# A change to a kernel

A Trainium2 kernel in raw Bass. Each change is traced through the code before it is run; then its result is given, and at the end why.

## The inputs

From the reference program:

~~~python
kernel_name = 'mk_conv_attn_hybrid_d4_conv_nchw128_r4_6cc230'
~~~

The reference program's inputs, by name, type and shape:

~~~text
x: float32 [32, 32, 16, 16]
L0_conv_g: float32 [32]
L0_conv_w_qkv: float32 [384, 32]
L0_conv_mem_kv: float32 [2, 4, 32, 4]
L0_conv_w_out: float32 [32, 128]
L0_conv_b_out: float32 [32]
L1_conv_weight_comp: float32 [32, 169]
L1_conv_kpe: float32 [1, 1, 51, 51]
L2_attn_v_matrix: float32 [4, 8, 1, 32, 32]
L2_attn_q_matrix: float32 [4, 8, 1, 32, 32]
L2_ffn_router_w: float32 [32, 8]
L2_ffn_router_b: float32 [8]
L2_ffn_expert_w: float32 [8, 32, 32]
L2_ffn_expert_b: float32 [8, 32]
L3_attn_Wq: float32 [32, 32]
L3_attn_bq: float32 [32]
L3_attn_Wk: float32 [32, 32]
L3_attn_bk: float32 [32]
L3_attn_Wv: float32 [32, 32]
L3_attn_bv: float32 [32]
L3_attn_Wu: float32 [32, 64]
L3_attn_bu: float32 [64]
L3_attn_pos_w: float32 [1023]
L3_attn_ln_gamma: float32 [64]
L3_attn_ln_beta: float32 [64]
L3_attn_Wf: float32 [64, 32]
L3_attn_bf: float32 [32]
L3_ffn_ffn_w1: float32 [33, 19, 32, 128]
L3_ffn_ffn_b1: float32 [33, 19, 128]
L3_ffn_ffn_w2: float32 [33, 19, 128, 32]
L3_ffn_ffn_b2: float32 [33, 19, 32]
L3_ffn_wq: float32 [33, 19, 32, 32]
L3_ffn_wk: float32 [33, 19, 32, 32]
L3_ffn_wv: float32 [33, 19, 32, 32]
L3_ffn_wo: float32 [33, 19, 32, 32]
L3_ffn_attn_mask: bool [33, 19]
L3_ffn_ffn_mask: bool [33, 19]
~~~

## The kernel

This version passes the check below. Parts that the changes do not touch are left out, as marked.

~~~python
import concourse.bass as bass
import numpy as np
from concourse import mybir
from contextlib import ExitStack
F32 = mybir.dt.float32
BF16 = mybir.dt.bfloat16
I32 = mybir.dt.int32
ALU = mybir.AluOpType
ACT = mybir.ActivationFunctionType
AXX = mybir.AxisListType.X
B, C, H, W = 32, 32, 16, 16
N = H * W
J, G = 4, 8
S = N // 128
COLS = G * N
CH = 512
NCH = COLS // CH
# ... lines 18 to 38 left out
        mm = pe.matmul(m.ps[32 * q:32 * q + 32, bank, 0:NQ], m.gather[:, g, :],
                       sq[:, g * N + q * NQ:g * N + (q + 1) * NQ], start=first, stop=final)
# ... lines 41 to 47 left out
    for bank, g0, g1 in SPREAD_SETS:
# ... lines 49 to 55 left out
    bank, g0, g1 = SPREAD_SETS[k // BANKS_FREE]
    at = (2 * k - g0) * NQ
# ... lines 58 to 60 left out
def keep_busy(pe, m, bank, n, what=None):
# ... lines 62 to 75 left out
    ps = m.ps
# ... lines 77 to 144 left out
def linear_attention(nc, m, sem, d):
    ps = m.ps
# ... lines 147 to 199 left out
    def rows_of(j):
        return slice(32 * j, 32 * j + 32)
# ... lines 202 to 223 left out
    with nc.Block() as block:
        @block.tensor
        def _(pe):
# ... lines 227 to 238 left out
            def key_maxima(w):
# ... lines 240 to 242 left out
                pe.matmul(ps[:, j, :], m.wqkv[rows_of(j), 128:256], xn[rows_of(j), g * N:(g + 2) * N],
                          start=True, stop=True).then_inc(kproj_ready, 1)
            def value_round(r):
                if r:
                    pe.wait_ge(v_copied, RND * r)
                for i in range(RND):
                    for j in range(J):
                        mm = pe.matmul(ps[:, 4 + j, i * 128:(i + 1) * 128], xn[rows_of(j), tokens(RND * r + i)],
                                       m.wvo[rows_of(j), :], start=True, stop=True)
                mm.then_inc(v_ready, 1)
            def key_round(r):
                if r:
                    pe.wait_ge(kexp_done, 2 * r)
                for i in range(RND):
                    u = RND * r + i
                    for j in range(J):
                        o = ps[:, 4 + j, i * 128:(i + 1) * 128]
                        pe.matmul(o, m.lsel[rows_of(j), u // S, :], m.kmrow[rows_of(j), :], start=True, stop=False)
                    for j in range(J):
                        o = ps[:, 4 + j, i * 128:(i + 1) * 128]
                        mm = pe.matmul(o, xn[rows_of(j), tokens(u)], m.wqkv[rows_of(j), 128:256],
                                       start=False, stop=True)
                mm.then_inc(k_ready, 1)
            def query_round(r):
                if r:
                    pe.wait_ge(qsub_done, RND * r)
                for i in range(RND):
                    for j in range(J):
                        mm = pe.matmul(ps[:, j, i * 128:(i + 1) * 128], xn[rows_of(j), tokens(RND * r + i)],
                                       m.wqkv[rows_of(j), 0:128], start=True, stop=True)
# ... lines 273 to 282 left out
            def context(first, end):
                for bank, b0, b1 in W2_BANKS:
                    for b in range(max(first, b0), min(end, b1)):
                        g, j = divmod(b, J)
                        for s in range(S):
                            u = S * g + s
                            for h in range(HEADS):
                                mm = pe.matmul(ps[rows_of(h), bank, (b - b0) * 33:(b - b0 + 1) * 33],
                                               ek[:, u, j, rows_of(h)], m.vtok1[u][:, j, h, :],
# ... lines 292 to 319 left out
            for h in range(HEADS):
                mm = pe.matmul(ps[rows_of(h), 6, 0:33], m.kemt[:, rows_of(h)], m.memvo[:, h, :],
# ... lines 322 to 346 left out
            for k in range(NCH):
                wait_copied(pe, 4 * k + 2)
                wait_copied(pe, 4 * k + 3)
                for h in range(2):
                    for j in range(J):
                        g = 2 * k + h
                        mm = pe.matmul(ps[rows_of(j), k, h * N:(h + 1) * N], m.w2[:, g * J + j, :],
# ... lines 354 to 456 left out
        def _(act):
# ... lines 458 to 465 left out
            def copy_values(u):
                i = u % RND
                act.activation(m.vtok1[u][:, :, :, 0:C],
                               ps[:, 4:8, i * 128:(i + 1) * 128].rearrange("p j (h c) -> p j h c", h=HEADS),
                               ACT.Copy).then_inc(v_copied, 1)
# ... lines 471 to 480 left out
            for r in range(NCH):
                act.wait_ge(v_ready, r + 1)
                for i in range(RND):
                    copy_values(RND * r + i)
# ... lines 485 to 572 left out
    ps = m.ps
# ... lines 574 to 606 left out
        bank = 4 if ci == LAST and s == 1 else (4 + ci) % 8
# ... lines 608 to 737 left out
def linear_transformer(nc, m, sem):
    ps = m.ps
# ... lines 740 to 748 left out
    m_ready = sem("lt_m_ready")
# ... lines 750 to 765 left out
        at = ps[group(j), first:first + J, 0:QS * 128].rearrange("p b (q r) -> p b q r", q=QS)
# ... lines 767 to 778 left out
    with nc.Block() as block:
        @block.tensor
        def _(pe):
# ... lines 782 to 804 left out
            for L in range(LAYERS):
# ... lines 806 to 824 left out
                mm.then_inc(m_ready, 1)
                if L < LAYERS - 1:
# ... lines 827 to 838 left out
                    elif L == 1:
# ... lines 840 to 858 left out
        def _(dve):
            mine = (2, 3)
            def keep(out, at, sem_):
                dve.tensor_copy(out, at).then_inc(sem_, 1)
            norm.dve(dve)
            for hf in range(2):
                dve.wait_ge(g_ready, hf + 1)
                for j in mine:
                    keep(*first_gram(j, hf), g_kept)
            for L in range(LAYERS):
                dve.wait_ge(p_ready, L + 1)
                keep(*low_or_high(0, 1), p_low)
                keep(*low_or_high(1, 1), p_high)
                dve.wait_ge(m_ready, L + 1)
# ... lines 873 to 878 left out
                if L < LAYERS - 1:
                    dve.wait_ge(r_ready, L + 1)
                    for j in mine:
                        keep(blocks(m.rc, j), on_diagonal(j, 0), r_kept)
                    dve.wait_ge(g_ready, L + 3)
                    for j in mine:
                        keep(blocks(m.gram, j), on_diagonal(j, 0), g_kept)
                    if L > 0:
                        dve.wait_ge(v_ready, L + 1)
                        for j in mine:
                            keep(blocks((m.wi, m.wc)[L - 1], j), on_diagonal(j, 4), v_kept)
            dve.wait_ge(zeroed, 1)
            dve.wait_ge(w_ready, 1)
            for j in mine:
                keep(m.wbd[group(j), :, group(j)].rearrange("p (q c) d -> p c q d", q=QS), on_diagonal(j, 0), w_kept)
# ... lines 894 to 898 left out
        def _(act):
            mine = (0, 1)
            def keep(out, at, sem_):
                act.activation(out, at, ACT.Copy).then_inc(sem_, 1)
# ... lines 903 to 906 left out
            for hf in range(2):
                act.wait_ge(g_ready, hf + 1)
                for j in mine:
                    keep(*first_gram(j, hf), g_kept)
            for L in range(LAYERS):
                act.wait_ge(p_ready, L + 1)
                keep(*low_or_high(0, 0), p_low)
                keep(*low_or_high(1, 0), p_high)
                act.wait_ge(m_ready, L + 1)
# ... lines 916 to 921 left out
                if L < LAYERS - 1:
                    act.wait_ge(r_ready, L + 1)
                    for j in mine:
                        keep(blocks(m.rc, j), on_diagonal(j, 0), r_kept)
                    act.wait_ge(g_ready, L + 3)
                    for j in mine:
                        keep(blocks(m.gram, j), on_diagonal(j, 0), g_kept)
                    act.wait_ge(v_ready, L + 1)
                    if L == 0:
                        keep(m.wc[:, :].rearrange("p (q i d) -> p i q d", q=QS, i=J),
                             ps[:, 4:8, 0:QS * 32].rearrange("p i (q d) -> p i q d", q=QS), v_kept)
                    else:
                        for j in mine:
                            keep(blocks((m.wi, m.wc)[L - 1], j), on_diagonal(j, 4), v_kept)
            act.wait_ge(zeroed, 1)
            act.wait_ge(w_ready, 1)
            for j in mine:
                keep(m.wbd[group(j), :, group(j)].rearrange("p (q c) d -> p c q d", q=QS), on_diagonal(j, 0), w_kept)
def mixture_of_experts(nc, m, sem):
    ps = m.ps
# ... lines 942 to 946 left out
    exp_done = sem("me_exp_done")
# ... lines 948 to 964 left out
    with nc.Block() as block:
# ... lines 966 to 1027 left out
        def _(dve):
# ... lines 1029 to 1036 left out
            def choose_experts(half):
# ... lines 1038 to 1058 left out
                dve.wait_ge(exp_done, half + 1)
# ... lines 1060 to 1087 left out
        def _(act):
            norm.act(act)
            for half in range(2):
                act.wait_ge(differences, half + 1)
                act.activation(lots(m.elg, half), lots(m.lg, half), ACT.Exp).then_inc(exp_done, 1)
# ... lines 1093 to 1101 left out
def squared_attention(nc, m, sem):
    ps = m.ps
    z = m.z
    vm = m.vm
    vtok = m.tmpA
# ... lines 1107 to 1121 left out
    pv_ready = sem("sa_pv_ready")
# ... lines 1123 to 1128 left out
    def rows_of(j):
        return slice(32 * j, 32 * j + 32)
# ... lines 1131 to 1133 left out
    with nc.Block() as block:
        @block.tensor
        def _(pe):
# ... lines 1137 to 1150 left out
            def scores(u0):
# ... lines 1152 to 1159 left out
                for s in range(S):
                    at = g * N + s * 128
                    for u in (u0, u0 + 1):
                        for k in range(2):
                            rows = rows_of(2 * order[u][2] + k)
# ... lines 1165 to 1168 left out
            def position(g, s):
# ... lines 1170 to 1173 left out
                pe.matmul(ps[:, 6 + g % 2, N:2 * N], vtok[:, (2 * g + s) * 128:(2 * g + s + 1) * 128],
                          m.relt[:, s, :], start=(s == 0), stop=(s == S - 1))
            def values(u0):
                g, h, _ = order[u0]
                if u0 % UG == 0:
                    if g == 0:
                        pe.wait_ge(v_biased, NCH)
                        for s in range(S):
                            position(0, s)
                    pe.wait_ge(v_spread, AH if g < 2 else 2 * AH)
                pe.wait_ge(act_done, u0 // 2 + 1)
                for s in range(S):
                    at = 0 if s == 0 else N
                    for k in range(2):
                        for u in (u0, u0 + 1):
                            j = 2 * order[u][2] + k
                            mm = pe.matmul(ps[rows_of(j), 6 + g % 2, s * 128:N], vm[:, (2 * g + s) * J + j, h, :],
                                           m.att[:, u % SLOTS, k, at:at + N - s * 128],
                                           start=(h == 0 and s == 0), stop=(h == AH - 1 and s == S - 1))
                            if k == 1 and s == S - 1:
                                mm.then_inc(pv_ready, 1)
                if g + 1 < G and u0 % UG >= UG - 2 * S:
                    position(g + 1, u0 % UG // 2 - S)
            for u in range(0, NU + LAG, 2):
# ... lines 1198 to 1202 left out
                if u >= LAG:
                    values(u - LAG)
        @block.vector
        def _(dve):
# ... lines 1207 to 1212 left out
            def copy_out(g):
                dve.wait_ge(pv_ready, UG * (g + 1))
# ... lines 1215 to 1219 left out
            for k in range(NCH):
                dve.wait_ge(v_ready, k + 1)
                dve.tensor_tensor(vtok[:, k * CH:(k + 1) * CH].rearrange("p (a d) -> p a d", d=32),
                                  ps[:, NCH + k, :].rearrange("p (a d) -> p a d", d=32),
                                  m.bv[:, None, :].broadcast_to([128, 16, 32]), ALU.add).then_inc(v_biased, 1)
            for u in range(NU):
                dve.wait_ge(scores_ready, u + 1)
                if u >= SLOTS:
                    dve.wait_ge(pv_ready, u - SLOTS + 1)
# ... lines 1229 to 1241 left out
        def _(act):
# ... lines 1243 to 1249 left out
            def silu_values(k):
                c = slice(k * CH, (k + 1) * CH)
                act.wait_ge(v_biased, k + 1)
                act.activation(vtok[:, c], vtok[:, c], ACT.Silu).then_inc(v_done, 1)
# ... lines 1254 to 1259 left out
            def spread_values(first, end):
                act.wait_ge(v_done, end)
                t = slice(4 * J * first, 4 * J * end)
                for h in range(AH):
                    c = slice(AHD * h, AHD * (h + 1))
                    act.activation(vm[:, t, h, c], vtok[:, first * CH:end * CH].rearrange("p (t d) -> p t d", d=32)[:, :, c],
# ... lines 1266 to 1295 left out
    both = ((1, m.pa), (0, m.sa))
# ... lines 1297 to 1314 left out
        for w, (i, part) in enumerate(both):
            for k in range(NCH):
                c = slice(k * CH, (k + 1) * CH)
                dve.wait_ge(norm.shifted, 2 * k + i + 1)
                dve.wait_ge(u_ready, NCH * w + k + 1)
                dve.scalar_tensor_tensor(part[:, c], ps[:, 4 * w + k, :], m.bu[:, i:i + 1], part[:, c],
                                         ALU.add, ALU.mult).then_inc(gated, 1)
        for k in range(NCH):
            c = slice(k * CH, (k + 1) * CH)
            dve.tensor_tensor(m.x[:, c], m.x[:, c], z[:, c], ALU.add).then_inc(summed, 1)
        for k in range(NCH):
            c = slice(k * CH, (k + 1) * CH)
            dve.wait_ge(relu_done, k + 1)
            dve.wait_ge(summed, k + 1)
            dve.tensor_tensor(m.x[:, c], m.x[:, c], m.tmpB[:, c], ALU.add).then_inc(summed, 1)
        last_norm.dve(dve, first)
    def run_act(act):
        norm.act(act)
        for k in range(NCH):
            act.wait_ge(f_ready, k + 1)
            act.activation(m.tmpB[:, k * CH:(k + 1) * CH], ps[:, k, :], ACT.Relu,
                           bias=m.bf[:, 0:1]).then_inc(relu_done, 1)
        last_norm.act(act)
    gate = Mem()
    gate.pe, gate.dve, gate.act, gate.done = run_pe, run_dve, run_act, last_norm.done
    m.gate = gate
def next_codes(dve, m, made, prod, n=0):
    dve.scalar_tensor_tensor(prod, m.codes[:, :, :], m.lim[:, 0:1], m.codes[:, :, :],
                             ALU.is_le, ALU.mult).then_inc(made, 1)
    dve.wait_ge(made, n + 1)
    dve.tensor_reduce(m.nextcode[:, :], prod.rearrange("a s o -> a o s"), AXX, ALU.max).then_inc(made, 1)
    dve.wait_ge(made, n + 2)
    dve.scalar_tensor_tensor(m.nextcode[:, :], m.revop[:, :], float(SPAN), m.nextcode[:, :],
                             ALU.mult, ALU.add).then_inc(made, 1)
    dve.wait_ge(made, n + 3)
    return n + 3
def routed_blocks(nc, m, sem):
    ps = m.ps
# ... lines 1353 to 1359 stand in the diff
    ut, vtok = m.tmpA, m.tmpB
    go = {e: sem("rb_go_" + e) for e in ("sp", "pe", "act", "pool", "dve")}
    tables = sem("rb_tables")
    zeroed = sem("rb_zeroed")
    ctl = sem("rb_ctl")
    cleared = sem("rb_cleared")
    added = sem("rb_added")
    NLOAD = 3
    PE_TURNS = 4
    NAMES = ("loaded", "up_loaded", "matrices", "mats_ready", "mats_masked", "u_ready", "u_copied", "vt_ready",
             "vt_copied", "s_ready", "max_done", "parts", "m_ready", "m_copied", "st_ready", "exp_done", "pv_ready",
             "y_kept", "halves_added", "sums_ready", "sums_turned", "sums_inverted", "inv_done", "y_made", "y_last",
             "z1_ready", "relu_a", "relu_v", "z2_ready",
             "z2_copied", "first_up", "first_relu", "first_ready", "first_read", "through")
    finished = sem("rb_finished")
    stored = sem("rb_stored")
    RELU_A, RELU_V = (0, 1, 2, 4, 6), (3, 5, 7)
    sets = []
    for p in range(2):
        sets.append({name: sem(f"rb{p}_{name}") for name in NAMES})
    def rows_of(j):
        return slice(32 * j, 32 * j + 32)
    def pair(h):
        return (2, 3) if h == 0 else (0, 1)
    def scored(g, h):
        return 2 * g + h + 1
    def state(eng, name, regs, p):
        eng.wait_ge(go[name], 1)
        eng.reg_load(regs, m.state[0:1, 4 * p:4 * p + 3])
        eng.sem_clear(go[name])
    def running(eng, regs):
        return eng.snap(regs[0]) < NB
    def in_turns(eng, regs, body, turns=2, first=0):
        def others(i):
            with eng.If(running(eng, regs)):
                body((first + i) % 2)
                if i + 1 < turns:
# ... lines 1397 to 1411 left out
    with nc.Block() as block:
# ... lines 1413 to 1430 left out
                sp.dma_start(m.w2f[p], row(m.d_w2)[0]).then_inc(sg["loaded"], 16)
                sp.dma_start(m.b2[:, p:p + 1], row(m.d_b2).broadcast_to([J, C, 1])).then_inc(sg["loaded"], 16)
                state(sp, "sp", regs, 1 - p)
            state(sp, "sp", regs, 0)
            in_turns(sp, regs, body)
            for k in range(NCH):
                sp.wait_ge(added, k + 1)
                sp.dma_start(m.d_out.rearrange("(g j) c n -> (j c) g n", j=J)[:, 2 * k:2 * k + 2, :],
                             m.x[:, k * CH:(k + 1) * CH].rearrange("p (g n) -> p g n", g=2)).then_inc(stored, 16)
            sp.wait_ge(stored, 16 * NCH)
        @block.tensor
        def _(pe):
            regs = registers(pe, "pe")
            def body(p, leading=False):
                sg, old = sets[p], sets[1 - p]
                def scores(g, j, half):
                    cols = slice(g * N, (g + 1) * N)
                    at = g * N + half * 128
                    return pe.matmul(ps[:, j, half * N:(half + 1) * N], ut[rows_of(j), at:at + 128], h[rows_of(j), cols],
                                     start=True, stop=True)
                def shift(g, j):
                    v = J * g + j
                    if v >= 3:
                        pe.wait_ge(sg["exp_done"], v - 2)
                    return pe.matmul(ps[:, turned_bank(g, j), :].rearrange("p (t n) -> p t n", t=S),
                                     m.sel[rows_of(j), g, :], m.mrow[rows_of(j), g % 2, None, :].broadcast_to([32, S, N]),
                                     start=True, stop=False)
                def turned(g, j, t):
                    at = g * N + t * 128
                    mm = pe.matmul(ps[:, turned_bank(g, j), t * N:(t + 1) * N], h[rows_of(j), at:at + 128],
                                   ut[rows_of(j), g * N:(g + 1) * N], start=False, stop=(t == S - 1))
                    if t == S - 1:
                        mm.then_inc(sg["st_ready"], 1)
                def pair_scores(g, h_):
                    for half in range(S):
                        for j in pair(h_):
                            mm = scores(g, j, half)
# ... lines 1468 to 1475 stand in the diff
                    mm.then_inc(sg["m_ready"], 1)
                def pair_turned(g, i):
                    a, b = 2 * i, 2 * i + 1
                    if i == 0:
                        pe.wait_ge(sg["m_copied"], g + 1)
                    shift(g, a)
                    shift(g, b)
                    ahead = g + 2 < G
                    if ahead:
                        pe.wait_ge(sg["max_done"], scored(g + 1, i))
                    for t in range(S):
                        if ahead:
                            for j in pair(i):
                                mm = scores(g + 2, j, t)
                            if t == S - 1:
                                mm.then_inc(sg["s_ready"], 1)
                        turned(g, a, t)
# ... lines 1493 to 1517 stand in the diff
                    pe.wait_ge(old["z2_copied"], k + 1)
                    pe.matmul(ps[:, bank, :], m.sabd[:, :], h[:, k * CH:(k + 1) * CH],
                              start=True, stop=True).then_inc(sg["u_ready"], 1)
                def token_values(q, bank):
                    for i in range(4):
                        t = 4 * q + i
                        mm = pe.matmul(ps[:, bank, i * 128:(i + 1) * 128], h[:, t * 128:(t + 1) * 128], m.vobd[:, :],
                                       start=True, stop=True)
                    mm.then_inc(sg["vt_ready"], 1)
                def matrices(q):
                    pe.wait_ge(sets[q]["matrices"], 16)
                    for i, (a, b) in enumerate(((0, 1), (2, 3))):
                        mm = pe.matmul(ps[:, 5, i * 128:(i + 1) * 128], m.wsm[q][:, a, :], m.wsm[q][:, b, :],
                                       start=True, stop=True)
                    mm.then_inc(sets[q]["mats_ready"], 1)
                def next_matrices():
                    state(pe, "pe", regs, 1 - p)
                    with pe.If(running(pe, regs)):
                        with pe.If(pe.snap(regs[2]) > 1):
                            matrices(1 - p)
                        with pe.Else():
                            pe.nop()
                def attention():
                    if leading:
                        matrices(p)
                    pe.wait_ge(sg["mats_masked"], 1)
                    project(0, 4)
                    pe.wait_ge(sg["mats_masked"], 2)
                    project(1, 5)
                    pe.wait_ge(sg["u_copied"], 1)
                    pair_scores(0, 0)
                    pair_scores(0, 1)
                    project(2, 7)
                    project(3, 6)
                    pe.sem_inc(old["through"], 1)
                    token_values(0, 4)
                    for i in range(2):
                        pe.wait_ge(sg["max_done"], scored(0, i))
                        pair_scores(1, i)
# ... lines 1557 to 1582 stand in the diff
                        k, half = divmod(r, 2)
                        if r >= 3:
                            wait_relu(pe, sg, r - 3)
                        for i in range(2):
                            j = 2 * half + i
                            mm = pe.matmul(ps[:, 2 * (r % 3) + i, :], m.w1[p][rows_of(j), :],
                                           h[rows_of(j), k * CH:(k + 1) * CH], start=True, stop=True)
# ... lines 1590 to 1596 stand in the diff
                    def first_token():
                        pe.wait_ge(sg["loaded"], 16 * NLOAD)
                        pe.wait_ge(sg["first_relu"], 1)
                        pe.matmul(ps[0:1, 7, 64:64 + C], m.ztok[:, 0:1], m.w2f[p], start=True, stop=False)
# ... lines 1601 to 1606 stand in the diff
                    first_token()
                    for k in range(NCH):
                        if k + 1 < NCH:
                            chunk_up(k + 1)
# ... lines 1611 to 1618 stand in the diff
                            next_matrices()
                        wait_relu(pe, sg, 2 * k)
                        wait_relu(pe, sg, 2 * k + 1)
                        for j in range(J):
                            mm = pe.matmul(ps[32 * j:32 * j + 32, 7 - k % 2, :], m.w2f[p], m.z1[:, (J * k + j) % 8, :],
                                           start=True, stop=True)
                        mm.then_inc(sg["z2_ready"], 1)
                def without_attention():
                    pe.wait_ge(old["z2_copied"], NCH)
                    pe.sem_inc(old["through"], 1)
                    pe.sem_inc(sg["y_kept"], G)
                    pe.sem_inc(sg["sums_turned"], G)
                    pe.sem_inc(sg["y_made"], G - 1)
                    pe.sem_inc(sg["y_last"], 1)
                def without_feed_forward():
                    pe.wait_ge(sg["y_made"], G - 1)
                    pe.wait_ge(sg["y_last"], 1)
                    pe.wait_ge(sg["up_loaded"], 16)
                    pe.wait_ge(sg["loaded"], 16 * NLOAD)
                    pe.sem_inc(sg["z2_copied"], NCH)
                    next_matrices()
                with pe.If(pe.snap(regs[2]) < 2):
                    without_attention()
                    feed_forward()
                with pe.Else():
                    attention()
                    with pe.If(pe.snap(regs[2]) < 3):
                        feed_forward()
                    with pe.Else():
                        without_feed_forward()
            gate.pe(pe)
            pe.sem_inc(sets[1]["z2_copied"], NCH)
            pe.wait_ge(gate.done, BANKS_FREE)
            keep_busy(pe, m, 0, 2)
            state(pe, "pe", regs, 0)
            with pe.If(running(pe, regs)):
                keep_busy(pe, m, 0, 3)
                pe.wait_ge(gate.done, NCH)
                body(0, True)
                in_turns(pe, regs, body, PE_TURNS, 1)
        @block.scalar
        def _(act):
            regs = registers(act, "act")
            def body(p):
                sg = sets[p]
                def attention():
                    for k, bank in enumerate((4, 5, 7, 6)):
                        act.wait_ge(sg["u_ready"], k + 1)
                        act.activation(ut[:, k * CH:(k + 1) * CH], ps[:, bank, :], ACT.Copy).then_inc(sg["u_copied"], 1)
                    def copy_values(k, bank):
                        act.wait_ge(sg["vt_ready"], k + 1)
                        act.activation(vtok[:, k * CH:(k + 1) * CH], ps[:, bank, :], ACT.Copy).then_inc(sg["vt_copied"], 1)
# ... lines 1671 to 1677 stand in the diff
                    for g in range(G):
                        for j in range(J):
# ... lines 1680 to 1693 stand in the diff
                                   bias=m.b2[:, p:p + 1]).then_inc(sg["z2_copied"], 1)
                def feed_forward():
                    act.wait_ge(sg["loaded"], 16 * NLOAD)
                    act.wait_ge(sg["first_up"], 1)
                    act.activation(m.ztok[:, 0:1], ps[:, 7, 0:1], ACT.Relu, bias=m.b1[:, p:p + 1])\
                        .then_inc(sg["first_relu"], 1)
                    def relu(r):
                        act.wait_ge(sg["z1_ready"], r + 1)
                        if r >= 4:
                            act.wait_ge(sg["z2_ready"], (r - 4) // 2 + 1)
                        act.activation(hidden_pair(r), ps[:, up_pair(r), :], ACT.Relu, bias=m.b1[:, p:p + 1])\
                            .then_inc(sg["relu_a"], 1)
                    relu(0)
                    relu(1)
                    relu(2)
                    down(0)
                    relu(4)
                    down(1)
                    relu(6)
                    down(2)
                    state(act, "act", regs, 1 - p)
                    down(NCH - 1)
                with act.If(act.snap(regs[2]) > 1):
                    attention()
                with act.Else():
                    act.nop()
                with act.If(act.snap(regs[2]) < 3):
                    feed_forward()
                with act.Else():
                    state(act, "act", regs, 1 - p)
                act.sem_inc(sg["through"], 1)
            gate.act(act)
            act.activation(m.warm[:, :], m.eps[0:1, 0:1], ACT.Exp)
            act.sem_inc(sets[1]["through"], 1)
            state(act, "act", regs, 0)
            in_turns(act, regs, body)
            act.activation(m.warm[:, :], m.eps[0:1, 0:1], ACT.Copy).then_inc(finished, 1)
        @block.gpsimd
        def _(pool):
            regs = registers(pool, "pool")
            pool.memset(m.parts[:, :, :, :, :], 0.0).then_inc(zeroed, 1)
            pool.wait_ge(zeroed, 1)
            def body(p):
                sg, old = sets[p], sets[1 - p]
                def split(g):
                    part = [m.parts[:, g % 2, :, :, 3 * g + i] for i in range(3)]
                    upper = [m.upper[:, g % 2, :, :, 3 * g + i, 1] for i in range(2)]
                    pool.wait_ge(sg["max_done"], scored(g, 1))
                    pool.tensor_tensor(part[1], part[0], upper[0], ALU.subtract).then_inc(sg["parts"], 1)
                    pool.wait_ge(sg["parts"], 2 * g + 1)
                    pool.tensor_tensor(part[2], part[1], upper[1], ALU.subtract).then_inc(sg["parts"], 1)
                def normalise(g):
                    pool.wait_ge(sg["inv_done"], g + 1)
                    pool.tensor_tensor(h[:, g * N:(g + 1) * N], m.yz[:, g, 0:N], m.yz[:, g, N:2 * N],
                                       ALU.mult).then_inc(sg["y_made"], 1)
                def add_halves(g, i):
                    pool.wait_ge(sg["exp_done"], J * g + 2 * i + 2)
                    if g >= 2:
                        pool.wait_ge(sg["sums_ready"], g - 1)
                    two = slice(2 * i, 2 * i + 2)
                    pool.tensor_tensor(m.esum[:, g % 2, two, :], m.et[:, g % 2, two, 0:N], m.et[:, g % 2, two, N:2 * N],
                                       ALU.add).then_inc(sg["halves_added"], 1)
# ... lines 1756 to 1769 stand in the diff
                    pool.sem_clear(old[name])
                pool.sem_inc(cleared, 1)
                with pool.If(pool.snap(regs[2]) > 1):
                    attention()
                with pool.Else():
                    pool.nop()
                state(pool, "pool", regs, 1 - p)
            state(pool, "pool", regs, 0)
            in_turns(pool, regs, body)
        @block.vector
        def _(dve):
            regs = registers(dve, "dve")
            def choose(p, again=True, row=None, read=None):
                n = 0
                def step(ins):
                    nonlocal n
                    ins.then_inc(ctl, 1)
                    n += 1
                    dve.wait_ge(ctl, n)
                r, sc = row, m.csc
                if row is None:
                    r = m.ht[0:1, 0:NOPS]
                    step(dve.transpose(m.ht[:, :], h[0:C, 0:C]))
                step(dve.tensor_reduce(sc[:, 0:1], r, AXX, ALU.max))
                step(dve.scalar_tensor_tensor(m.ckey[:, :], r, sc[:, 0:1], m.nextcode[:, :], ALU.is_ge, ALU.mult))
                if read is not None:
                    dve.sem_inc(read, 1)
                step(dve.tensor_reduce(sc[:, 1:2], m.ckey[:, :], AXX, ALU.max))
                step(dve.tensor_scalar(m.packed[:, :], sc[:, 1:2], -1.0, float((TOP + 1) * SPAN - 1),
                                       ALU.mult, ALU.add))
                if again:
                    dve.wait_ge(cleared, 1)
                    dve.sem_clear(cleared)
                st = m.state[:, 4 * p:4 * p + 3]
                dve.tensor_scalar(st[:, 1:2], m.packed[:, :], 2, 31, ALU.logical_shift_right,
                                  ALU.bitwise_and).then_inc(ctl, 1)
                dve.tensor_scalar(st[:, 2:3], m.packed[:, :], 3, None, ALU.bitwise_and).then_inc(ctl, 1)
                step(dve.tensor_scalar(st[:, 0:1], m.packed[:, :], 7, 63, ALU.logical_shift_right, ALU.bitwise_and))
                dve.wait_ge(ctl, n + 2)
                for x in go.values():
                    dve.sem_inc(x, 1)
                dve.tensor_scalar(m.lim[:, :], st[:, 0:1], -128.0, float(SPAN - 1 - 128), ALU.mult,
                                  ALU.add).then_inc(ctl, 1)
                dve.wait_ge(ctl, n + 3)
                dve.sem_clear(ctl)
            def candidates():
                next_codes(dve, m, ctl, m.cprod[:, :, :])
                dve.sem_clear(ctl)
            def body(p):
                sg = sets[p]
                def attention():
                    dve.wait_ge(sg["mats_ready"], 1)
                    dve.scalar_tensor_tensor(m.sabd[:, :], ps[:, 5, 0:128], float(C) ** -0.5, m.blkone[:, :],
                                             ALU.mult, ALU.mult).then_inc(sg["mats_masked"], 1)
                    dve.tensor_tensor(m.vobd[:, :], ps[:, 5, 128:256], m.blkone[:, :], ALU.mult).then_inc(sg["mats_masked"], 1)
                    candidates()
                    dve.wait_ge(zeroed, 1)
                    def maximum(g, h_):
                        a = pair(h_)[0]
                        dve.wait_ge(sg["s_ready"], scored(g, h_))
                        if g >= 2:
                            dve.wait_ge(sg["m_ready"], g - 1)
                        dve.tensor_reduce(m.parts[:, g % 2, :, a:a + 2, 3 * g].rearrange("p s i -> p i s"),
                                          ps[:, a:a + 2, :].rearrange("p i (s m) -> p i s m", s=S),
                                          AXX, ALU.max).then_inc(sg["max_done"], 1)
                    def copy_maxima(g):
                        dve.wait_ge(sg["m_ready"], g + 1)
# ... lines 1837 to 1843 stand in the diff
                        dve.wait_ge(sg["sums_inverted"], g + 1)
                        dve.transpose(m.yz[:, g, N:2 * N].rearrange("p (b c) -> p b c", c=32),
# ... lines 1846 to 1853 stand in the diff
                            maximum(g, i)
                    for g in range(G):
# ... lines 1856 to 1868 stand in the diff
                def feed_forward():
                    dve.wait_ge(sg["loaded"], 16 * NLOAD)
                    dve.wait_ge(sg["first_ready"], 1)
                    choose(1 - p, row=ps[0:1, 7, 64:64 + NOPS], read=sg["first_read"])
                    def relu(r):
                        dve.wait_ge(sg["z1_ready"], r + 1)
                        if r >= 4:
                            dve.wait_ge(sg["z2_ready"], (r - 4) // 2 + 1)
                        dve.tensor_scalar(hidden_pair(r), ps[:, up_pair(r), :], m.b1[:, p:p + 1], 0.0, ALU.add,
                                          ALU.max).then_inc(sg["relu_v"], 1)
                    for r in RELU_V:
                        relu(r)
                    state(dve, "dve", regs, 1 - p)
                with dve.If(dve.snap(regs[2]) > 1):
                    attention()
                with dve.Else():
                    candidates()
                with dve.If(dve.snap(regs[2]) < 3):
                    feed_forward()
                with dve.Else():
                    dve.wait_ge(sg["y_made"], G - 1)
                    dve.wait_ge(sg["y_last"], 1)
                    choose(1 - p)
                    state(dve, "dve", regs, 1 - p)
                dve.sem_inc(sg["through"], 1)
            def first_choice():
                dve.wait_ge(gate.done, 1)
                choose(0, again=False)
            gate.dve(dve, first_choice)
            dve.sem_inc(sets[1]["through"], 1)
            state(dve, "dve", regs, 0)
            in_turns(dve, regs, body)
            dve.wait_ge(gate.done, NCH)
            dve.wait_ge(finished, 1)
            for k in range(NCH):
                c = slice(k * CH, (k + 1) * CH)
                dve.tensor_tensor(m.x[:, c], m.x[:, c], h[:, c], ALU.add).then_inc(added, 1)
def place(nc, m, ctx):
    def sb(name, shape, dt=F32):
        return ctx.enter_context(nc.sbuf_tensor(name, shape, dt))
    m.ps = ctx.enter_context(nc.psum_tensor("ps", [128, 8, CH], F32))
# ... lines 1910 to 1916 left out
    def view(at, names, dims, dt=F32, base=R_):
# ... lines 1918 to 1936 left out
    at = 2064
# ... lines 1938 to 1951 left out
    at = 2 * r
# ... lines 1953 to 1964 left out
    at = 3 * r + COLS + 1024
# ... lines 1966 to 1968 left out
    at = 0
# ... lines 1970 to 1987 left out
    m.yz = view(2 * r + 4096, "", [G, 2 * N])
    m.atab = view(3 * r, "", [512])
    m.sel = view(3 * r, "", [G, 128], BF16)
    m.esum = view(3 * r + 3072, "", [2, J, N])
# ... lines 1992 to 1994 left out
    m.sumt = view(3 * r + 5120, "", [N])
# ... lines 1996 to 1998 left out
        out, at = [], 0
# ... lines 2000 to 2020 left out
    m.ones32 = sb("ones32", [128, 32])
# ... lines 2022 to 2044 left out
    at = COLS + 12 * N + 6 * CH + 2 * N
# ... lines 2046 to 2070 left out
def load_first(nc, m, sem, d):
# ... lines 2072 to 2079 left out
    with nc.Block() as block:
# ... lines 2081 to 2096 left out
        def _(pool):
# ... lines 2098 to 2100 left out
            pool.memset(m.ones32[:, :], 1.0).then_inc(set_up, 1)
# ... lines 2102 to 2358 left out
~~~

## The check

Each version is built for the chip and then run in the instruction-level simulator with its race detector on. The run must end, and the outputs must be finite and agree with the reference within bounds. A version can fail by a data race, a semaphore race, a deadlock, NaN or inf, wrong values, a read of memory that it has not written, or a refusal by the build. The simulator fills memory that was never written with NaN and refuses most reads of bytes that still belong to an earlier tile. The race detector takes semaphore waits and drains, with what follows from them, as order. Queue order serves between TensorE's matmuls and transposes, except in the row-tile case below; on another engine it does not order a compute instruction's write after an earlier compute instruction's read, whatever the distance. It also counts as data races, when nothing orders them, two engines on one PSUM bank and 32-partition quadrant, reads included; two matmuls from different row tiles of one tiling mode into one bank and quadrant; and two Pool instructions in which different Q7 cores both read or both write the same 16 partitions, the cores being counted from each operand's start partition. A wait on an engine's compute instruction covers its earlier compute instructions. Most reads of SBUF or PSUM bytes last written under another tensor's name are refused, padding included.

## Change 1, to the kernel above

~~~diff
--- before.py
+++ after.py
@@ -1353,7 +1353,14 @@
     h = m.h
     RING = (4, 5, 7)
     def m_ps(g):
-        return ps[:, 7 if g == 0 else 2, 0:N // 2].bitcast(BF16)
+        return ps[:, (7, 2)[g] if g < 2 else 6, 0:N // 2].bitcast(BF16)
+    SUMMED = G - 2
+    def sums_at(g):
+        if g < SUMMED:
+            return ps[:, 6, N:2 * N]
+        return ps[:, 7, N:2 * N] if g == SUMMED else ps[:, 4, 0:N]
+    def values_at(g):
+        return ps[:, 6 if g < G - 1 else 5, 0:N]
     def turned_bank(g, j):
         return RING[(J * g + j) % 3]
     gate = m.gate
@@ -1468,8 +1475,10 @@
                     mm.then_inc(sg["s_ready"], 1)
                 def maxima(g):
                     pe.wait_ge(sg["parts"], 2 * (g + 1))
-                    if 1 <= g < G - 1:
+                    if g == 1:
                         pe.wait_ge(sg["max_done"], scored(g + 1, 0))
+                    if g == 2:
+                        pe.wait_ge(sg["vt_copied"], NCH)
                     for s in range(S):
                         mm = pe.transpose(m_ps(g)[:, s * 128:(s + 1) * 128],
                                           m.upper[:, g % 2, s, :, :, 1].rearrange("p j r -> p (j r)"), m.identb[:, :])
@@ -1493,25 +1502,28 @@
                         turned(g, b, t)
                 def values(g):
                     pe.wait_ge(sg["exp_done"], J * (g + 1))
-                    if g >= 1:
+                    if 1 <= g < G - 1:
                         pe.wait_ge(sg["sums_turned"], g)
+                    if g + 2 < G:
+                        pe.wait_ge(sg["m_copied"], g + 3)
                     for t in range(S):
                         for j in range(J):
                             at = (2 * g + t) * 128 + 32 * j
-                            mm = pe.matmul(ps[rows_of(j), 6, 0:N], vtok[:, at:at + 32],
+                            mm = pe.matmul(values_at(g)[rows_of(j), :], vtok[:, at:at + 32],
                                            m.et[:, g % 2, j, t * N:(t + 1) * N], start=(t == 0), stop=(t == S - 1))
                     mm.then_inc(sg["pv_ready"], 1)
                 def sums(g):
-                    pe.wait_ge(sg["y_kept"], g + 1)
-                    if g < G - 1:
+                    if g < SUMMED:
+                        pe.wait_ge(sg["y_kept"], g + 1)
                         pe.wait_ge(sg["halves_added"], 2 * (g + 1))
                         for j in range(J):
-                            mm = pe.matmul(ps[rows_of(j), 6, N:2 * N], m.ones32[:, :], m.esum[:, g % 2, j, :],
+                            mm = pe.matmul(sums_at(g)[rows_of(j), :], m.ones32[:, :], m.esum[:, g % 2, j, :],
                                            start=True, stop=True)
                     else:
+                        pe.wait_ge(sg["exp_done"], J * G - 2 if g == SUMMED else J * G)
                         for t in range(S):
                             for j in range(J):
-                                mm = pe.matmul(ps[rows_of(j), 6, N:2 * N], m.ones32[:, :],
+                                mm = pe.matmul(sums_at(g)[rows_of(j), :], m.ones32[:, :],
                                                m.et[:, g % 2, j, t * N:(t + 1) * N], start=(t == 0), stop=(t == S - 1))
                     mm.then_inc(sg["sums_ready"], 1)
                 def project(k, bank):
@@ -1557,26 +1569,28 @@
                     pe.wait_ge(tables, 16)
                     pe.wait_ge(sg["u_copied"], NCH)
                     maxima(0)
-                    token_values(1, 5)
-                    pe.wait_ge(sg["vt_copied"], 2)
+                    token_values(1, 6)
+                    pe.wait_ge(sg["vt_copied"], 1)
                     for g in range(G):
                         pair_turned(g, 0)
                         if g == 0:
+                            pe.wait_ge(sg["vt_copied"], 2)
                             token_values(2, 6)
-                        elif g == 1:
-                            pe.wait_ge(sg["vt_copied"], NCH)
-                        if g >= 1:
-                            values(g - 1)
+                        else:
+                            if g >= 2:
+                                sums(g - 2)
+                            if g + 1 < G:
+                                maxima(g + 1)
                         pair_turned(g, 1)
                         if g == 0:
+                            maxima(1)
                             pe.wait_ge(sg["vt_copied"], 3)
                             token_values(3, 6)
-                        if g + 1 < G:
-                            maxima(g + 1)
-                        if g >= 1:
-                            sums(g - 1)
+                        else:
+                            values(g - 1)
+                    sums(G - 2)
+                    sums(G - 1)
                     values(G - 1)
-                    sums(G - 1)
                 def feed_forward():
                     pe.wait_ge(sg["up_loaded"], 16)
                     def up(r):
@@ -1590,7 +1604,8 @@
                         mm.then_inc(sg["z1_ready"], 1)
                     def chunk_up(k):
                         pe.wait_ge(sg["y_made"], min(2 * k + 2, G - 1))
-                        if k == NCH - 1:
+                        if k == 1:
+                            pe.wait_ge(sg["sums_turned"], G)
                             pe.wait_ge(sg["y_last"], 1)
                         up(2 * k)
                         up(2 * k + 1)
@@ -1601,6 +1616,7 @@
                         pe.matmul(ps[0:1, 7, 64:64 + C], m.b2[0:C, p:p + 1], m.ident32[0:C, :],
                                   start=False, stop=True).then_inc(sg["first_ready"], 1)
                     pe.wait_ge(sg["y_made"], 1)
+                    pe.wait_ge(sg["sums_turned"], G - 1)
                     pe.matmul(ps[:, 7, 0:1], m.w1[p][0:C, :], h[0:C, 0:1], start=True, stop=True)\
                         .then_inc(sg["first_up"], 1)
                     chunk_up(0)
@@ -1611,8 +1627,7 @@
                         if k == 0:
                             pe.wait_ge(sg["first_read"], 1)
                         if k == 1:
-                            pe.wait_ge(sg["y_kept"], G)
-                            pe.wait_ge(sg["sums_turned"], G)
+                            pe.wait_ge(sg["y_kept"], G - 1)
                         if k >= 2:
                             pe.wait_ge(sg["z2_copied"], k - 1)
                         if k == NCH - 1:
@@ -1671,7 +1686,7 @@
                     copy_values(0, 4)
                     act.wait_ge(sg["m_ready"], 1)
                     act.activation(m.mrow[:, 0, :], m_ps(0), ACT.Copy).then_inc(sg["m_copied"], 1)
-                    copy_values(1, 5)
+                    copy_values(1, 6)
                     def keep(g):
                         act.wait_ge(sg["pv_ready"], g + 1)
                         act.activation(m.yz[:, g, 0:N], ps[:, 6, 0:N], ACT.Copy).then_inc(sg["y_kept"], 1)
@@ -1680,14 +1695,13 @@
                             act.wait_ge(sg["st_ready"], J * g + j + 1)
                             if g >= 2 and j == 0:
                                 act.wait_ge(sg["pv_ready"], g - 1)
-                                act.wait_ge(sg["halves_added"], 2 * (g - 1))
+                                act.wait_ge(sg["halves_added"], 2 * min(g - 1, SUMMED))
                             act.activation(m.et[:, g % 2, j, :], ps[:, turned_bank(g, j), :], ACT.Exp)\
                                 .then_inc(sg["exp_done"], 1)
                             if g == 0 and j % 2:
                                 copy_values(2 + j // 2, 6)
-                            if g >= 1 and j == 1:
-                                keep(g - 1)
-                    keep(G - 1)
+                        if g >= 1:
+                            keep(g - 1)
                 def down(k):
                     act.wait_ge(sg["z2_ready"], k + 1)
                     act.activation(h[:, k * CH:(k + 1) * CH], ps[:, 7 - k % 2, :], ACT.Identity,
@@ -1756,14 +1770,16 @@
                 def attention():
                     split(0)
                     split(1)
-                    add_halves(0, 0)
-                    for g in range(1, G):
-                        add_halves(g - 1, 1)
-                        if g + 1 < G:
-                            split(g + 1)
+                    for g in range(G):
+                        if g < SUMMED:
                             add_halves(g, 0)
-                        if g >= 2:
-                            normalise(g - 2)
+                        if g >= 3:
+                            normalise(g - 3)
+                        if g + 2 < G:
+                            split(g + 2)
+                        if g < SUMMED:
+                            add_halves(g, 1)
+                    normalise(G - 3)
                     normalise(G - 2)
                 pool.wait_ge(old["through"], 3)
                 for name in NAMES:
@@ -1837,7 +1853,7 @@
                         dve.tensor_copy(m.mrow[:, g % 2, :], m_ps(g)).then_inc(sg["m_copied"], 1)
                     def invert(g):
                         dve.wait_ge(sg["sums_ready"], g + 1)
-                        dve.transpose(m.sumt[:, :], ps[:, 6, N:2 * N]).then_inc(sg["sums_turned"], 1)
+                        dve.transpose(m.sumt[:, :], sums_at(g)).then_inc(sg["sums_turned"], 1)
                         dve.wait_ge(sg["sums_turned"], g + 1)
                         dve.reciprocal(m.sinv[:, :], m.sumt[:, 0:N:32]).then_inc(sg["sums_inverted"], 1)
                     def spread_inverses(g):
@@ -1846,8 +1862,8 @@
                                       m.sinv[:, :].unsqueeze(2).broadcast_to([128, N // 32, 32])).then_inc(sg["inv_done"], 1)
                         if g == G - 1:
                             dve.wait_ge(sg["inv_done"], g + 1)
-                            dve.wait_ge(sg["y_kept"], g + 1)
-                            dve.tensor_tensor(h[:, g * N:(g + 1) * N], m.yz[:, g, 0:N], m.yz[:, g, N:2 * N],
+                            dve.wait_ge(sg["pv_ready"], g + 1)
+                            dve.tensor_tensor(h[:, g * N:(g + 1) * N], values_at(g), m.yz[:, g, N:2 * N],
                                               ALU.mult).then_inc(sg["y_last"], 1)
                     for g in range(2):
                         for i in range(2):
@@ -1856,13 +1872,14 @@
                         if g + 2 < G:
                             maximum(g + 2, 0)
                         if g >= 2:
-                            spread_inverses(g - 2)
+                            invert(g - 2)
                         if g + 1 < G:
                             copy_maxima(g + 1)
-                        if g >= 1:
-                            invert(g - 1)
                         if g + 2 < G:
                             maximum(g + 2, 1)
+                        if g >= 2:
+                            spread_inverses(g - 2)
+                    invert(G - 2)
                     spread_inverses(G - 2)
                     invert(G - 1)
                     spread_inverses(G - 1)
~~~

### Trace

1. The diff, hunk by hunk.
- Placement: `m_ps(g)` is bank 7 for g=0, bank 2 for g=1, and bank 6 (fp32 columns 0:128) for g>=2. `sums_at` is bank 6 columns 256:512 for g<6, bank 7 columns 256:512 for g=6, bank 4 columns 0:256 for g=7. `values_at` is bank 6 columns 0:256, bank 5 for g=7.
- `maxima`: the `max_done` wait stays only for g=1; g=2 waits `vt_copied` 4.
- `values`/`sums`: new `m_copied` wait, `sums_turned` wait dropped for g=7; `sums` of 6 and 7 use `m.et` directly.
- PE attention loop: token_values(1) goes to bank 6; `sums(g-2)`, then `maxima(g+1)`, now sit between the two `pair_turned` calls, and `values(g-1)` comes last.
- Feed-forward: `sums_turned` and `y_last` waits move, and the `y_kept` wait drops to G - 1.
- ACT: copy_values(1) reads bank 6, `keep(g-1)` follows all four exps, `halves_added` is capped at 12.
- Pool: the order and lag of `add_halves`, `split` and `normalise` change.
- DVE: `invert` reads `sums_at(g)`, the last multiply reads PSUM bank 5, and `invert(g-2)` comes before `copy_maxima(g+1)`.

2. Token values in bank 6. PE runs `project(3, 6)`, then waits `u_copied` 4, then `token_values(1, 6)`. `token_values(2, 6)` follows `vt_copied` 2, and `token_values(3, 6)` follows `vt_copied` 3. Bank 4 is freed for shift(0,0) by `vt_copied` 1. Bank 5 was drained under `u_copied` 4. These handovers are ordered.

3. `maxima(1)` in bank 2. scores(2, pair 0) wrote banks 2 and 3 in `pair_turned(0, 0)`. Is that read finished? `pe.wait_ge(sg["max_done"], scored(g + 1, 0))` waits for 5, which is DVE's maximum(2,0). The next write of bank 2 is scores(3,·) in `pair_turned(1, 0)`, after `m_copied` 2. Closed both ways.

4. `mrow[:, g % 2]` is overwritten by `copy_maxima(g)` after `m_ready` g+1. The previous readers, shift(g-2, ·), are issued before maxima(g): for g=3 they are shift(1, ·) in iteration 1, while maxima(3) is in iteration 2. The wait on maxima covers earlier PE instructions, so the earlier placement does no harm.

5. Bank 6 from iteration 1 on. PE order by trip:
- g=1: pair_turned(1,0), maxima(2), pair_turned(1,1), values(0).
- g=2: pair_turned(2,0), sums(0), maxima(3), pair_turned(2,1), values(1).
- g=6: pair_turned(6,0), sums(4), maxima(7), pair_turned(6,1), values(5).
- g=7: pair_turned(7,0), sums(5), pair_turned(7,1), values(6).

maxima(2) waits `vt_copied` 4, so ACT's last token copy is over. values(0) waits `m_copied` 3, so DVE's `copy_maxima(2)` has read bank 6. sums(0) waits `y_kept` 1, so ACT has kept values(0). That same wait shields the overwrite of columns 0:128 by maxima(3).

6. Which engine reads bank 6 after sums(0)? DVE's `invert(0)`: `dve.wait_ge(sg["sums_ready"], g + 1)`, then `dve.transpose(m.sumt[:, :], sums_at(g))`, all 128 partitions of bank 6, columns 256:512. Directly after sums(0), PE issues maxima(3), which transposes into bank 6, columns 0:128, all 128 partitions. Does anything make maxima(3) follow that read? Its printed waits are `parts` 8, a g==1 line and a g==2 line. Only `parts` 8 applies.

7. Could `parts` 8 imply `sums_turned` 1? The count comes from Pool's `split(3)`, which waits `max_done` scored(3,1)=8. DVE makes that eighth increment in trip g=1, `maximum(3, 1)`. `invert(0)` is in trip g=2, after maximum(4,0). Pool issues split(3) in its trip g=1, after add_halves(1,0) (`exp_done` 6) and before `normalise(0)`, which is in trip 3. Neither leads back to invert(0).

8. Other routes from invert(0) to maxima(3): `sums(0)` itself waits `y_kept` 1 (ACT) and `halves_added` 2 (Pool), both before its `sums_ready`, which invert(0) needs. No wait stands between the two on PE. The first PE wait on `sums_turned` 1 is in `values(1)`, after pair_turned(2,1), later than maxima(3). `copy_maxima(3)` follows invert(0) on DVE, but it is a consumer of maxima(3), so it orders nothing before it. The pair is therefore unordered.

9. Disjoint columns do not help. The Trainium skill's page on PSUM says a TensorE write and a VectorE read on the same bank and quadrant collide whatever the address, and the check counts such a pair. The same pair recurs as maxima(4) with invert(1), up to maxima(7) with invert(4). Before the change, `m_ps` for g>=1 was bank 2, so maxima never met the sums in bank 6.

10. Does a deadlock stop the run earlier? DVE trip 2: maximum(4,0) needs `m_ready` 3 (maxima(2), PE trip 1) and scores from pair_turned(2,0). invert(0) needs sums(0), which needs ACT keep(0) after exp of g=1 and `halves_added` 2, Pool's trip 0 after split(2) with `max_done` 6. pair_turned(2,0) needs `m_copied` 3, given in DVE trip 1. Pool's add_halves(2,0) needs `sums_ready` 1 and `exp_done` 10, both available from PE trip 2 up to sums(0). normalise(0), in Pool trip 3, needs `inv_done` 1, the end of DVE trip 2. Last trip: exp(7) needs `pv_ready` 6 and `halves_added` 12, from add_halves(5,1) with `exp_done` 24 and `sums_ready` 4. No cycle appears.

11. The tail. v=29 is bank 7, v=30 bank 4, v=31 bank 5. sums(6) in bank 7 waits `exp_done` 30; sums(7) in bank 4 and values(7) in bank 5 follow `exp_done` 32. The final multiply has one PSUM tensor input and one SBUF input on DVE, which is legal, and waits `pv_ready` 8. The first-token matmul in bank 7 waits `sums_turned` 7, so sums(6) has been read. Chunk 1 waits `sums_turned` 8 and `y_last` 1 before reusing bank 4 or 5. These close.

12. Weighing. Data values look right, because maxima and sums occupy separate columns and each sums matmul is complete before the transpose clears bits. No hang is found. The fault met first is the unordered bank 6 pair in attention trip 2: PE's maxima(3) write beside DVE's invert(0) read. It follows from the missing edge rather than from unusual timing, since maxima(3) is queued right behind the matmul that releases the read. The forecast is a data race by PSUM bank conflict.

Verdict before the run: it fails with a data race (chance of passing: 4 in 100).

### Result

The version failed with a data race.

~~~text
PsumBankConflict: PSUM bank conflict (core 0): DVE READ(ps) and the earlier PE WRITE(ps) both use PSUM bank 6, partitions 0-31, and nothing orders them: the earlier instruction is PE instruction #2475 and engine DVE is only synchronized with PE instructions through #2473.
Prior Instruction I-5843 :  PE Matmult out=[dt.bfloat16@ps_set+6272:[[8192, 128], [1, 128]]] in=[dt.bfloat16@identb_set:[[128, 128], [1, 128]], dt.bfloat16@R_set+61185:[[65536, 128], [2, 128]]] start_tensor_calc=True stop_tensor_calc=True is_transpose=True tile_size=(128, 128) tile_position=(0, 0)  update:S[rb1_m_ready]++1
Current Instruction I-9111 : DVE StreamTranspose wait:S[rb1_sums_ready]>=1 out=[dt.float32@R_set+29696:[[32768, 128], [1, 256]]] in=[dt.float32@ps_set+3328:[[4096, 128], [1, 256]]]  update:S[rb1_sums_turned]++1
~~~

## Trying a fix

Steps 6 to 9 found it: #2475 is the second transpose of maxima(3) in bank 6, I-9111 the read in invert(0). maxima needs `sums_turned` g-2. A like missing edge: sums(6) lost its `y_kept` wait, so normalise(6) may read `m.yz` before keep(6) writes it.

~~~diff
--- before.py
+++ after.py
@@ -1480,4 +1480,6 @@
                     if g == 2:
                         pe.wait_ge(sg["vt_copied"], NCH)
+                    if g >= 3:
+                        pe.wait_ge(sg["sums_turned"], g - 2)
                     for s in range(S):
                         mm = pe.transpose(m_ps(g)[:, s * 128:(s + 1) * 128],
@@ -1759,4 +1761,5 @@
                 def normalise(g):
                     pool.wait_ge(sg["inv_done"], g + 1)
+                    pool.wait_ge(sg["y_kept"], g + 1)
                     pool.tensor_tensor(h[:, g * N:(g + 1) * N], m.yz[:, g, 0:N], m.yz[:, g, N:2 * N],
                                        ALU.mult).then_inc(sg["y_made"], 1)
~~~

maxima(3) to maxima(7) now follow invert(0) to invert(4). DVE issues each of those reads before the matching `copy_maxima`, and each needs only the sums matmul already queued, so no cycle forms. The `y_kept` wait orders keep(6) before normalise(6) and, through `y_made`, before the next block reuses bank 6; values(6) does not depend on Pool's last steps. The remaining risk is a tail overlap in the left-out buffer layout. Chance of passing: 85 in 100.

The patched version passed the check.

The run confirms both waits together; neither was tested alone, and the patched version was not run on a chip. The patch cures the conflict. The overlap that it takes away, maxima(3) to maxima(7) beside the DVE read, was the conflict itself. The `y_kept` wait changes the order only for normalise(6), since `sums` already waits it below SUMMED. The forecast's "each needs only the sums matmul already queued" is false: in DVE's trip g=2, maximum(4,0) comes first and waits `s_ready` 9 and `m_ready` 3, both from work queued on PE earlier.

## Why change 1 failed

The deciding rule is in the check and in the Trainium skill's page on PSUM: a TensorE write and a VectorE read that may run at the same time in one bank and quadrant conflict even at disjoint columns. Before the change, maxima after g=0 used bank 2 and the sums used bank 6. On a chip, overlap can raise `PSUM_COLLISION` and corrupt the read (not run).

The second edge follows another rule: a Pool read of SBUF needs a chain of waits from the ACT write.

The trace in hindsight. The forecast was right, by the real cause. Steps 6 to 9 decided it, and they hold.

The trace missed a second missing edge. For g=6, `inv_done` 7 no longer implies `y_kept` 7, because sums(6) waits only `exp_done` 30, while keep(6) follows the four exps of g=7. The patched version closes it in `normalise`. No run shows that race by itself.

The passing run settles the deadlock question of step 10 only for the patched version. The failing run stopped at the conflict.

To carry over. When a change moves a PSUM tile into a bank shared with another result, check each of its accesses against every other engine's reads and writes of that bank and quadrant, even at disjoint columns. When a wait is dropped from a producer, also check the later consumers that relied on it through the semaphore chain.
